# A change to a kernel

A Trainium2 kernel in raw Bass. Each change is traced through the code before it is run; then its result is given, and at the end why.

## The inputs

From the reference program:

~~~python
kernel_name = 'mk_adaln_d2_jaxref_r8_8990a8'
~~~

The reference program's inputs, by name, type and shape:

~~~text
L0_attn_hidden_states: float32 [4, 1024, 128]
L0_attn_Wq: float32 [128, 1024]
L0_attn_Wk: float32 [128, 256]
L0_attn_Wv: float32 [128, 256]
L0_attn_Wo: float32 [1024, 128]
L0_ffn_gate_w: float32 [8, 128]
L0_ffn_w1: float32 [8, 128, 352]
L0_ffn_w2: float32 [8, 176, 128]
L0_c: float32 [4, 128]
L0_wmod: float32 [128, 768]
L1_attn_W_in: float32 [128, 256]
L1_attn_conv_w: float32 [128, 1, 4]
L1_attn_conv_b: float32 [128]
L1_attn_W_xproj: float32 [128, 33]
L1_attn_log_A: float32 [128, 16]
L1_attn_D_param: float32 [128]
L1_attn_W_out: float32 [128, 128]
L1_ffn_router_w: float32 [128, 8]
L1_ffn_w1: float32 [8, 128, 512]
L1_ffn_w2: float32 [8, 512, 128]
L1_ffn_bias: float32 [1, 1, 128]
L1_c: float32 [4, 128]
L1_wmod: float32 [128, 768]
~~~

## The kernel

This version passes the check below. Parts that the changes do not touch are left out, as marked.

~~~python
from contextlib import ExitStack
import numpy as np
import concourse.bass as bass
from concourse import mybir
F32 = mybir.dt.float32
F32R = mybir.dt.float32r
I32 = mybir.dt.int32
BF16 = mybir.dt.bfloat16
ALU = mybir.AluOpType
ACT = mybir.ActivationFunctionType
AX = mybir.AxisListType.X
P = 128
BATCH, SEQ, HID = 4, 1024, 128
TOK = BATCH * SEQ
TILES = TOK // P
TPB = SEQ // P
# ... lines 17 to 29 left out
        self.step, self.n, self.at = step, on.n if on else 0, {}
    def add(self, key):
        self.n += self.step
        self.at[key] = self.n
# ... lines 34 to 40 left out
class Modulation:
    ROOM = 2 * BATCH + 6 * HID + 2 * BATCH * HID
    COLS, GATES = 3, 11
    def __init__(self, nc, ctx, sems, banks, layer, c_t, wmod, mod_t, gate_bc, rows_bc=None, room=None):
        if room is None:
            room = ctx.enter_context(nc.sbuf_tensor(f"mod{layer}", [P, self.ROOM], F32))
        at = 2 * BATCH
# ... lines 48 to 74 left out
    def tensor_rows(self, e):
        for w, j in enumerate((2, 5)):
# ... lines 77 to 80 left out
        if self.rows_bc is not None:
            e.wait_ge(self.done.sem, self.GATES)
            for w, j in enumerate((3, 4)):
# ... lines 84 to 114 left out
def row_stats(e, x, stats, mv, tiles, c):
    for i in tiles:
        st = e.bn_stats(stats[:, i, :], x[:, i, :])
    st.then_inc(c.sem, c.up())
    e.wait_ge(c.sem, c.n)
    for i in tiles:
        st = e.bn_aggr(mv[:, i, :], stats[:, i, :])
    st.then_inc(c.sem, c.up())
class NormSignals:
    def __init__(self, nc, sems):
        self.had_std, self.stats, self.by_pool, self.by_dve, self.turned, self.out_act, self.out_dve = (
            Mark(nc, sems, f"ln_{n}") for n in ("std", "stats", "norm_pool", "norm_dve", "tr", "out_act", "out_dve"))
class Norm:
    def __init__(self, nc, ctx, signals, banks, name, x, mv, mod_t, shift, scale, h_t, ident, eps,
                 rows_bc=None, h=None, score=None):
        def sb(n, shape):
            return ctx.enter_context(nc.sbuf_tensor(f"{n}{name}", shape, F32))
# ... lines 132 to 137 left out
        self.had_std, self.stats, self.turned = signals.had_std, signals.stats, signals.turned
# ... lines 139 to 141 left out
        self.stats.add((name, "rstd")), self.stats.add((name, "nmr"))
# ... lines 143 to 155 left out
    def normed(self, e, i, c):
        e.wait_ge(self.stats.sem, self.stats.at[self.name, "nmr"])
# ... lines 158 to 177 left out
    def vector(self, e):
        e.wait_ge(self.had_std.sem, self.had_std.at[self.name])
        e.reciprocal(self.rstd[:, :], self.std[:, :]).then_inc(self.stats.sem, 1)
        e.wait_ge(self.stats.sem, self.stats.at[self.name, "rstd"])
        e.scalar_tensor_tensor(self.nmr[:, :], self.mv[:, :, 0], -1.0, self.rstd[:, :], ALU.mult, ALU.mult).then_inc(self.stats.sem, 1)
# ... lines 183 to 238 left out
def attention_tensors(nc, ctx, wo):
    def sb(name, shape):
        return ctx.enter_context(nc.sbuf_tensor(name, shape, F32))
# ... lines 242 to 272 left out
NBANK = 6
# ... lines 274 to 290 left out
RUN_OF = {unit: n for n, run in enumerate(RUNS) for unit in run}
def attention_plan():
    order = []
    def spread(steps, start, end):
        total = sum(cost for cost, *_ in steps)
        used = 0.0
        for cost, *together in steps:
            at = used + (MIDDLE * cost if len(together) > 1 else 0.0)
            order.extend((start + (end - start) * at / total, step) for step in together)
            used += cost
    for g in range(GROUPS):
# ... lines 302 to 316 left out
        for j, batch in enumerate(BATCHES):
            for i, unit in enumerate(batch):
# ... lines 319 to 322 left out
            late += [("pv", g) + unit for unit in batch] + [("sum", g, n) for n in dict.fromkeys(RUN_OF[unit] for unit in batch)]
        spread(second, g + S2_START, g + S2_END)
        order.extend((g + S2_END + LATE, step) for step in late)
# ... lines 326 to 331 left out
        elif g % HKV == HKV - 1:
            order.append((g + OUT - 0.001, ("again", g // HKV)))
            for n in range(TPB):
# ... lines 335 to 337 left out
                order.append((at + 0.0199, ("stats", g // HKV, n)))
# ... lines 339 to 341 left out
    for at, step in list(order):
        if step[0] == "s2":
            order.append((at + LAG_EXP2, ("exp2",) + step[1:]))
        elif step[0] == "sum" and RUNS[step[2]][-1][0] == RUNS[step[2]][-1][1] and RUNS[step[2]][-1][0] % 2:
# ... lines 346 to 349 left out
def attention(nc, sems, a, h_t, attn_t, wo, ident, eps, zeros, stats, mv, mod_t, gates, slots_in, sorted_in, slots_zero):
    x = h_t[:, :].rearrange("p (t n) -> p t n", n=HID)
    timed = attention_plan()
    plan = [step for _, step in timed]
    with ExitStack() as ctx:
        def sb(name, shape, dt=F32):
            return ctx.enter_context(nc.sbuf_tensor(name, shape, dt))
        def pb(name, shape):
            return ctx.enter_context(nc.psum_tensor(name, shape, F32))
        def mark(name, step=1):
            return Mark(nc, sems, name, step)
        weights = attention_tensors(nc, ctx, wo)
        wq, wk, wv, wo, cos, sin, mask_f = weights
# ... lines 363 to 380 left out
        mod = Modulation(nc, ctx, sems, [ring[:, (NBANK - 1) * BANK:NBANK * BANK], ps_o[:, :], ps_l[:, :]], 0, a["c_t0"], a["wmod0"],
                         mod_t, gates, room=attn_t[:, :, :, :].rearrange("p k j n -> p (k j n)")[:, 0:Modulation.ROOM])
        gate_bc = gates[0]
        first_in, loaded, late_in, consts, by_pool = (
            sems.enter_context(nc.semaphore(f"attn_{n}")) for n in ("x0", "in", "late", "consts", "zero"))
# ... lines 386 to 412 left out
        bank, before, had, held = {}, {}, [None] * NBANK, [0.0] * NBANK
        had[0:TPB // 4] = [("turn", 0, n) for n in range(TPB // 4)]
        for at, step in timed:
# ... lines 416 to 462 left out
            elif kind == "sum":
# ... lines 464 to 497 left out
        rot_order = {key: i for i, key in enumerate(rot_keys)}
        unit_keys, o_keys, sum_keys = list(s2_pe.at), list(o_norm.at), list(sum_pe.at)
        unit_order = {key: i for i, key in enumerate(unit_keys)}
        o_order = {key: i for i, key in enumerate(o_keys)}
        sum_order = {key: i for i, key in enumerate(sum_keys)}
# ... lines 503 to 521 left out
        def tensor(e):
            mod.tensor_cols(e)
# ... lines 524 to 526 left out
            mod.tensor_rows(e)
            e.wait_ge(loaded, EARLY * 16)
            e.wait_ge(consts, 6)
            for step in plan:
# ... lines 531 to 576 left out
                elif kind == "pv":
                    g, qb, kb = key
                    i = unit_order[key]
                    if kb == 0 and qb % 2 == 0:
                        e.wait_ge(v_copy.sem, v_copy.at[g,])
                        if g == 0 and qb == 0:
                            e.wait_ge(mod.done.sem, mod.GATES)
# ... lines 584 to 593 left out
                elif kind == "sum":
# ... lines 595 to 620 left out
        def vector(e):
# ... lines 622 to 627 left out
            for i in range(TPB):
                st = e.bn_stats(stats[:, i, :], x[:, i, :])
            st.then_inc(x_stats.sem, 1)
            e.wait_ge(x_stats.sem, x_stats.at[0, "bn"])
            for i in range(TPB):
                st = e.bn_aggr(mv[:, i, :], stats[:, i, :])
            st.then_inc(x_stats.sem, 1)
            mod.vector_cols(e)
# ... lines 636 to 641 left out
            for step in plan:
                kind, key = step[0], step[1:]
                if kind == "gates":
                    mod.vector_rows(e)
                elif kind == "xstat":
# ... lines 647 to 649 left out
                    st = e.bn_stats(stats[:, i, :], x[:, i, :])
                    if i == TILES - 1:
                        st.then_inc(x_stats.sem, 1)
                elif kind == "xscale":
                    e.wait_ge(x_stats.sem, x_stats.at[1, "bn"])
                    for i in range(TPB, TILES):
                        st = e.bn_aggr(mv[:, i, :], stats[:, i, :])
# ... lines 657 to 694 left out
                elif kind == "take":
# ... lines 696 to 698 left out
                    if g == 0 and pair == 0:
                        e.wait_ge(mod.done.sem, mod.GATES)
# ... lines 701 to 711 left out
                elif kind == "stats":
                    b, n = key
                    e.wait_ge(added.sem, added.at[key])
                    row_stats(e, x, stats, mv, [b * TPB + n], row_chain)
# ... lines 716 to 719 left out
        def scalar(e):
            mod.scalar(e)
# ... lines 722 to 726 left out
            e.wait_ge(mod.done.sem, mod.COLS)
# ... lines 728 to 832 left out
        def sync(e):
# ... lines 834 to 837 left out
            mod.sync(e)
            load_attention(e, a, weights, x, loaded, late_in)
# ... lines 840 to 895 left out
class FirstChoice:
    def __init__(self, nc, ctx, sems, iota, tri):
        def sb(n, s, dt=F32):
            return ctx.enter_context(nc.sbuf_tensor(f"f_{n}", list(s), dt))
        def sem(n):
            return sems.enter_context(nc.semaphore(f"first_{n}"))
# ... lines 902 to 907 left out
        self.best, self.red, self.base, self.rank, self.late = (sb(n, (P, TPB)) for n in ("best", "red", "base", "rank", "late"))
# ... lines 909 to 955 left out
    def count(self, e, b, bank):
# ... lines 957 to 965 left out
    def place(self, e, b, bank, counted):
# ... lines 967 to 972 left out
        e.tensor_reduce(self.rank[:, :], self.prod[:, :, :].rearrange("p e t -> p t e"), AX, ALU.add).then_inc(c.sem, c.up())
        yield
        e.wait_ge(c.sem, c.n)
        e.tensor_scalar(self.late[:, :], self.rank[:, :], float(CAPACITY), 2.0 * NE * CAPACITY, ALU.is_ge, ALU.mult).then_inc(c.sem, c.up())
        yield
        e.wait_ge(c.sem, c.n)
        e.tensor_tensor(self.late[:, :], self.late[:, :], self.rank[:, :], ALU.add).then_inc(c.sem, c.up())
# ... lines 980 to 982 left out
class SecondChoice:
    def __init__(self, nc, ctx, sems, first):
        def sb(n, s=(P, TILES, NE)):
            return ctx.enter_context(nc.sbuf_tensor(f"d_{n}", list(s), F32))
        def sem(n):
            return sems.enter_context(nc.semaphore(f"slot_{n}"))
        self.first = first
        self.ex, self.left, self.cand = sb("ex", (P, TILES, NE + 1)), sb("left"), sb("cand")
        self.mask, self.upto, self.keep, self.prod = (sb(n, (P, NE, TILES)) for n in ("mask", "upto", "keep", "prod"))
        self.red, self.base, self.rank, self.late, self.sum = (sb(n, (P, TILES)) for n in ("red", "base", "rank", "late", "sum"))
        self.weight = sb("weight", (P, 2, TILES))
        self.ps_rank = ctx.enter_context(nc.psum_tensor("ps_rank", [P, NE, TILES], F32))
        self.kept, self.chosen, self.ranked, self.slotted, self.less_dve, self.ex_act = (
            sem(n) for n in ("keep", "chosen", "rank_pe", "made", "less", "exp"))
        self.chain = Steps(nc, sems, "slot_dve")
    def scalar(self, e):
        e.wait_ge(self.less_dve, 1)
        e.activation(self.ex[:, :, :], self.first.less[:, :, :], ACT.Exp).then_inc(self.ex_act, 1)
    def tensor(self, e):
        e.wait_ge(self.chosen, 2)
        e.matmul(self.ps_rank[:, :, :], self.first.less_one[:, :], self.mask[:, :, :], start=True, stop=False)
        e.matmul(self.ps_rank[:, :, :], self.first.ones[:, :], self.upto[:, :, :], start=False, stop=True).then_inc(self.ranked, 1)
    def vector(self, e):
        c, first, shape, slots = self.chain, self.first, [P, TILES, NE], float(NE * CAPACITY)
        less, left, cand = first.less, self.left, self.cand
        second = less[:, :, NE]
        e.memset(self.keep[:, :, :], 1.0).then_inc(self.kept, 1)
        for b in range(BATCH):
            ts = slice(b * TPB, (b + 1) * TPB)
            e.scalar_tensor_tensor(left[:, ts, :], first.mask[:, b, :, :].rearrange("p e t -> p t e"), -3e38, less[:, ts, 0:NE],
                                   ALU.mult, ALU.add).then_inc(c.sem, c.up())
        e.wait_ge(self.kept, 1)
        e.memset(self.keep[:, :, 0:1], 0.0).then_inc(self.kept, 1)
        e.wait_ge(c.sem, c.n)
        e.tensor_reduce(second, left[:, :, :], AX, ALU.max).then_inc(self.less_dve, 1)
        e.wait_ge(self.less_dve, 1)
        e.tensor_tensor(cand[:, :, :], left[:, :, :], less[:, :, NE:NE + 1].to_broadcast(shape), ALU.is_equal).then_inc(c.sem, c.up())
        e.wait_ge(c.sem, c.n)
        e.tensor_tensor(cand[:, :, :], cand[:, :, :], each(first.no, shape), ALU.add).then_inc(c.sem, c.up())
        e.wait_ge(c.sem, c.n)
        e.tensor_reduce(self.red[:, :], cand[:, :, :], AX, ALU.max).then_inc(c.sem, c.up())
        e.wait_ge(c.sem, c.n)
        e.tensor_tensor(self.mask[:, :, :].rearrange("p e t -> p t e"), each(first.yes, shape), wide(self.red[:, :], shape),
                        ALU.is_equal).then_inc(self.chosen, 1)
        e.wait_ge(self.chosen, 1)
        e.wait_ge(self.kept, 2)
        e.tensor_tensor_scan(self.upto[:, :, :].rearrange("p e t -> p (e t)"), self.keep[:, :, :].rearrange("p e t -> p (e t)"),
                             self.mask[:, :, :].rearrange("p e t -> p (e t)"), 0.0, ALU.mult, ALU.add).then_inc(self.chosen, 1)
        e.tensor_scalar(self.base[:, :], self.red[:, :], -slots, slots, ALU.mult, ALU.add).then_inc(c.sem, c.up())
        e.wait_ge(self.ranked, 1)
        e.tensor_tensor(self.prod[:, :, :], self.ps_rank[:, :, :], self.mask[:, :, :], ALU.mult).then_inc(c.sem, c.up())
        e.wait_ge(c.sem, c.n)
        e.tensor_reduce(self.rank[:, :], self.prod[:, :, :].rearrange("p e t -> p t e"), AX, ALU.add).then_inc(c.sem, c.up())
        e.wait_ge(c.sem, c.n)
        e.tensor_scalar(self.late[:, :], self.rank[:, :], float(CAPACITY), 2.0 * NE * CAPACITY, ALU.is_ge, ALU.mult).then_inc(c.sem, c.up())
        e.wait_ge(c.sem, c.n)
        e.tensor_tensor(self.late[:, :], self.late[:, :], self.rank[:, :], ALU.add).then_inc(c.sem, c.up())
        e.wait_ge(c.sem, c.n)
        e.tensor_tensor(first.slot[:, 1, :], self.late[:, :], self.base[:, :], ALU.add).then_inc(self.slotted, 1)
    def weigh(self, e):
        c = self.chain
        e.wait_ge(self.ex_act, 1)
        e.tensor_reduce(self.sum[:, :], self.ex[:, :, 0:NE], AX, ALU.add).then_inc(c.sem, c.up())
        e.wait_ge(c.sem, c.n)
        e.reciprocal(self.weight[:, 0, :], self.sum[:, :]).then_inc(c.sem, c.up())
        e.wait_ge(c.sem, c.n)
        e.tensor_tensor(self.weight[:, 1, :], self.weight[:, 0, :], self.ex[:, :, NE], ALU.mult).then_inc(c.sem, c.up())
def send(e, first, h, slots_in, k, i, done):
    e.indirect_dma_start(slots_in[k][:, :], bass.IndirectOffsetOnAxis(ap=first.slot[:, k, i:i + 1], axis=0), h[:, i, :], None,
                         bounds_check=E1 * CAPACITY - 1, oob_is_err=False).then_inc(done, 16)
def refine(e, r, var, t, c):
    e.scalar_tensor_tensor(t, var, EPS, r, ALU.add, ALU.mult).then_inc(c.sem, c.up())
    e.wait_ge(c.sem, c.n)
    e.tensor_tensor(t, t, r, ALU.mult).then_inc(c.sem, c.up())
    e.wait_ge(c.sem, c.n)
    e.tensor_scalar(t, t, -0.5, 1.5, ALU.mult, ALU.add).then_inc(c.sem, c.up())
    e.wait_ge(c.sem, c.n)
    e.tensor_tensor(r, r, t, ALU.mult).then_inc(c.sem, c.up())
    e.wait_ge(c.sem, c.n)
NC = E0 * F0 // P
NCHUNK = TOK // BANK
LAG = 2
DENSE = SEQ // BANK
UNITS0 = DENSE * NC
NBLOCK = 2 * TPB + E0
SETS, PAIRS = NBLOCK // 4, NBLOCK // 2
HALF = F0 // 2
def blocks_of(q):
# ... lines 1071 to 1077 stand in the diff
        behind.setdefault(k, []).extend(steps)
    def put_among(q, *steps):
        among.setdefault(q, []).extend(steps)
    for c in range(NC - 3):
        put(c, ("w", c + 3))
    put(0, ("score", 2), ("back", 2), ("ln", 3), ("rows", 0))
    put(1, ("score", 3), ("back", 3), ("rows", 1), ("route", 1))
    for n, at in NORMED_AT.items():
        put(at[0], ("norm", n))
        put(at[1], ("ln", n))
        put(at[2], ("score", n), ("back", n))
    put(3, ("less",))
    put(4, ("flush",), ("rstd", 1), ("exp", 1), ("count", 1))
    put(5, ("flush",), ("weights", 1))
    put(6, ("rank", 1), ("place", 1))
    put(9, ("flush",), ("fine", 1), ("route", 2))
    put(12, ("flush",), ("exp", 2), ("count", 2))
    put(13, ("flush",), ("weights", 2), ("regs", 1))
# ... lines 1096 to 1114 stand in the diff
            if b == 3:
                put_among(k, *pair)
            elif k < UNITS0:
# ... lines 1118 to 1131 stand in the diff
        plan.append(("up", k))
        if k >= LAG:
            plan.append(("down", k - LAG))
        if k == NC + LAG + 1:
            plan.append(("stats", 0))
        plan += behind.get(k, [])
    pairs = (BATCH - 1) * PAIRS
    plan.append(("xt", 0))
    for q in range(pairs):
        plan.append(("sup", q))
        if q < 2:
            plan.append(("down", UNITS0 - LAG + q))
        if q % 2 and q + 1 < pairs:
            plan.append(("xt", q // 2 + 1))
        if q >= 1:
            plan.append(("htr", q - 1))
        if q >= 2:
            plan.append(("dn", q - 2))
        plan += among.get(q, [])
    plan += [("htr", pairs - 1), ("dn", pairs - 2), ("dn", pairs - 1)]
    return plan
def experts(nc, sems, a, x, x_again, attn_t, wo, stats, mv, mod_t, gates, gate, iota, ident, eps, slots_zero, sorted_in, sorted_out, marks, past, slot, h_t, later, later_in,
            cw, w_in, w_tap):
    plan = experts_plan()
    spare = [step for step in plan if step[0] in ("out", "ln", "tr", "up", "mod", "ln2", "tap", "back", "rank", "xt", "htr")]
    turn = {step: i for i, step in enumerate(spare)}
    shift, scale = 3, 4
    pairs = (BATCH - 1) * PAIRS
    with ExitStack() as ctx:
        def sb(n, s, dt=F32):
            return ctx.enter_context(nc.sbuf_tensor(f"e_{n}", s, dt))
        def sem(n):
            return sems.enter_context(nc.semaphore(f"e_{n}"))
        w1 = sb("w1", [P, 2, E0 * F0])
        w_hi, w_lo = (sb(f"w1{n}", [P, 2, E0 * F0], F32R) for n in ("hi", "lo"))
        w2 = sb("w2", [P, NC, HID])
        rows_in, rows = sb("rows_in", [2 * E0, E0 * F0]), sb("rows", [P, E0 * F0], F32R)
        log_var, rstd, nmr = (sb(n, [P, TILES]) for n in ("log_var", "rstd", "nmr"))
        rstd2, nmr2 = (sb(n, [P, TPB]) for n in ("rstd2", "nmr2"))
        xn = [sb(f"xn{i}", [P, 4, HID]) for i in range(2)]
        h = [sb(f"h{i}", [P, BANK]) for i in range(2)]
        h_hi, h_lo = (sb(f"h_{n}", [P, SEQ], F32R) for n in ("hi", "lo"))
        less, ex = sb("less", [P, TILES, E0 + 1]), sb("ex", [P, TILES, E0 + 1])
        no, yes = sb("no", [P, E0]), sb("yes", [P, E0])
        left, cand, prod = (sb(n, [P, TILES, E0]) for n in ("left", "cand", "prod"))
        mask = [sb(f"mask{i}", [P, TILES, E0]) for i in range(2)]
        best, red, w_top, w_next = (sb(n, [P, TILES]) for n in ("best", "red", "w_top", "w_next"))
        combine, comb2 = sb("combine", [P, TILES, E0]), sb("comb2", [P, TILES, 2, E0], F32R)
        comb_t = [sb(f"comb_t{i}", [P, BANK], F32R) for i in range(2)]
        silu = [sb(f"silu{i}", [P, BANK]) for i in range(2)]
        both = [sb(f"both{i}", [P, BANK]) for i in range(2)]
        hid = [sb(f"hid{i}", [P, BANK]) for i in range(4)]
        scaled = [sb(f"scaled{i}", [P, 4, HID]) for i in range(2)]
        xt_hi, xt_lo = ([sb(f"xt_{n}{i}", [P, BANK], F32R) for i in range(2)] for n in ("hi", "lo"))
        sorted_rows = [sb(f"sorted{i}", [P, 4, HID + 1]) for i in range(4)]
        got_rows = w1[:, :, :].rearrange("p s n -> p (s n)")[:, 0:2 * TPB * HID].rearrange("p (k t n) -> p k t n", k=2, n=HID)
        w2s = sb("w2s", [P, 2, E0 * F0])
        room = attn_t[:, :, :, :].rearrange("p k j n -> p (k j n)")[:, 2 * SEQ:2 * SEQ + 4 * TPB * (HID + 1)]
        tok = [[room[:, (2 * i + j) * TPB * (HID + 1):(2 * i + j + 1) * TPB * (HID + 1)].rearrange("p (t n) -> p t n", n=HID + 1)
                for j in range(2)] for i in range(2)]
        landing = attn_t[:, :, :, :].rearrange("p k j n -> p (k j n)")[:, 2 * SEQ:2 * SEQ + TOK].rearrange("p (t n) -> p t n", n=HID)
        tri, ones, less_one = sb("tri", [P, P]), sb("ones", [P, P]), sb("less_one", [P, P])
        both_masks, upto, keep, pos = (sb(n, [P, E0, TPB]) for n in ("both_masks", "upto", "keep", "pos"))
        steps, one, need, end, start = (sb(n, [P, E0]) for n in ("steps", "one", "need", "end", "start"))
        more, picked, slot_f = sb("more", [P, E0, E0]), sb("picked", [P, 2 * TPB, E0]), sb("slot_f", [P, 2 * TPB])
        ranks = sb("ranks", [P, E0 * TPB + E0])
        blocks, over, of_f = sb("blocks", [1, NBLOCK]), sb("over", [1, NBLOCK, E0]), sb("of_f", [1, NBLOCK])
        of = sb("of", [1, BATCH - 1, NBLOCK], I32)
        ct, sct, wm = sb("ct", [P, BATCH]), sb("sct", [P, BATCH]), sb("wm", [P, 6 * HID])
        sign, size = (sb(n, [P, BATCH, HID]) for n in ("sign", "size"))
        ps = ctx.enter_context(nc.psum_tensor("ps_moe0", [P, 7, BANK], F32))
        ps_route = ctx.enter_context(nc.psum_tensor("ps_route0", [P, TILES, E0], F32))
        ps_up = [ps[:, 2 * i:2 * i + 2, :] for i in range(2)]
        ps_c = [ps[:, 4 + i, :] for i in range(2)]
        ps_dn = ps[:, 6, :].rearrange("p (j n) -> p j n", n=HID)
        gate_in, w1_in, w2_in, rows_in_done, mod_in = (sem(f"{n}_in") for n in ("gate", "w1", "w2", "rows", "mod"))
        zeroed, rstd_act, nmr_dve, norm0_dve, norm_pool, ln_pe, h_act, hi_act, lo_pool, w_act, w_pool, rows_dve = (
            sem(n) for n in ("zero", "rstd", "nmr", "norm0", "norm", "ln", "h", "hi", "lo", "w_hi", "w_lo", "rows"))
        score_pe, less_dve, ex_act, comb, mod_silu, mod_pe = (sem(n) for n in ("score", "less", "ex", "comb", "mod_silu", "mod_pe"))
        tr_pe, up0_pe, up1_pe, rep_pe, dn_pe, comb_copy, silu_act, both_dve, hid_dve, scale_dve, add_pool = (
            sem(n) for n in ("tr", "up0", "up1", "rep", "dn", "comb_t", "silu", "both", "hid", "scale", "add"))
        tap_pe, tap_dve = (sem(n) for n in ("tap_pe", "tap"))
# ... lines 1214 to 1224 left out
        rstd2_act, nmr2_dve, norm2_pool, ln2_pe, h2_act = (sem(n) for n in ("rstd2", "nmr2", "norm2", "ln2", "h2"))
        row_chain, route_chain, mod_chain = (Steps(nc, sems, f"e_{n}") for n in ("stats", "route", "mod_dve"))
        PARTS = (slice(0, TILES - TPB), slice(TILES - TPB, TILES))
        phase = {n: p for p, (first, end) in enumerate(PHASES) for n in range(first, end)}
        MOD_READ = (3, 7, 11)
        def spare_read(i):
# ... lines 1231 to 1235 left out
            if kind == "ln2":
# ... lines 1237 to 1239 left out
            if kind == "mod":
                return mod_chain.sem, MOD_READ[n]
            if kind == "tap":
# ... lines 1243 to 1245 left out
            if kind == "rank":
# ... lines 1247 to 1261 left out
        def tensor(e):
            expert = {}
            for step in plan:
                kind = step[0]
                if kind in ("out", "ln", "tr", "mod", "ln2", "tap", "back", "rank", "xt", "htr"):
# ... lines 1267 to 1284 left out
                elif kind == "tap":
# ... lines 1286 to 1289 left out
                elif kind == "ln2":
# ... lines 1291 to 1307 left out
                elif kind == "rank":
# ... lines 1309 to 1313 left out
                elif kind == "regs":
                    b = step[1]
                    e.wait_ge(placed, placed0 + b)
                    _, expert[b] = nc.values_load_multi_w_load_instructions(
                        of[0:1, b - 1, :], engines=[mybir.EngineType.PE], min_val=0, max_val=(E0 - 1) * F0,
                        skip_runtime_bounds_check_because="the table is a count of experts held to at most seven, times the width of one")
# ... lines 1320 to 1361 left out
                elif kind == "mod":
# ... lines 1363 to 1373 left out
                elif kind == "up":
# ... lines 1375 to 1385 left out
                    for m, done in enumerate((up0_pe, up1_pe)):
# ... lines 1387 to 1450 left out
        def weights(e, p):
# ... lines 1452 to 1472 left out
            if p:
# ... lines 1474 to 1477 left out
                for k, w in enumerate((w_top, w_next)):
# ... lines 1479 to 1495 left out
        def count(e, b):
# ... lines 1497 to 1507 left out
        def place(e, b):
            c, ts = route_chain, slice(b * TPB, (b + 1) * TPB)
            rank, total = ranks[:, 0:E0 * TPB].rearrange("p (e t) -> p e t", t=TPB), ranks[:, E0 * TPB:E0 * TPB + E0]
# ... lines 1511 to 1526 left out
            e.scalar_tensor_tensor(pos[:, :, :], per(start[:, :], [P, E0, TPB]), float(P), rank, ALU.mult, ALU.add).then_inc(c.sem, c.up())
# ... lines 1528 to 1563 left out
        def modulation(e, part):
            c = mod_chain
            i = turn["mod", part]
# ... lines 1567 to 1582 left out
        def vector(e):
# ... lines 1584 to 1590 left out
            for step in plan:
# ... lines 1592 to 1602 left out
                elif kind == "rows":
# ... lines 1604 to 1606 left out
                    row_stats(e, x, stats, mv, range(tile, tile + 4), row_chain)
# ... lines 1608 to 1611 left out
                elif kind == "fine2":
                    e.wait_ge(rstd2_act, 2)
                    small.append(fine(e, rstd2[:, :], mv[:, 0:TPB, 1], nmr2[:, :], mv[:, 0:TPB, 0], nmr2_dve))
                elif kind == "flush":
# ... lines 1616 to 1639 left out
                elif kind == "weights":
                    small.append(weights(e, step[1]))
                    if step[1] == 0:
                        between(1000)
                elif kind == "count":
                    small.append(count(e, step[1]))
                elif kind == "place":
# ... lines 1647 to 1650 left out
                    e.tensor_copy(ranks[:, :], ps_c[turn["rank", b] % 2][:, 0:E0 * TPB + E0]).then_inc(rank_read, 1)
                    small.append(place(e, b))
# ... lines 1653 to 1677 left out
                elif kind == "sum":
                    half = step[1]
                    e.wait_ge(add_pool, DENSE + 2 * half + 2)
                    row_stats(e, x, stats, mv, range(TPB + 4 * half, TPB + 4 * half + 4), row_chain)
                elif kind == "mod":
                    modulation(e, step[1])
                elif kind == "tap":
# ... lines 1685 to 1706 left out
                elif kind == "stats":
                    n = step[1]
                    e.wait_ge(add_pool, n + 1)
                    row_stats(e, x, stats, mv, range(4 * n, 4 * n + 4), row_chain)
        def scalar(e):
            e.wait_ge(zeroed, 2)
            for step in plan:
# ... lines 1714 to 1722 left out
                elif kind == "rstd2":
# ... lines 1724 to 1728 left out
                    e.activation(rstd2[:, :], log_var[:, 0:TPB], ACT.Exp, scale=-0.5).then_inc(rstd2_act, 1)
                elif kind == "ln2":
# ... lines 1731 to 1782 left out
                elif kind == "exp":
# ... lines 1784 to 1802 left out
        def gpsimd(e):
# ... lines 1804 to 1812 left out
            for step in plan:
# ... lines 1814 to 1833 left out
                elif kind == "gather":
# ... lines 1835 to 1843 left out
                elif kind == "pull":
# ... lines 1845 to 1855 left out
                elif kind == "gain":
# ... lines 1857 to 1870 left out
                elif kind == "norm2":
# ... lines 1872 to 1874 left out
                    for j in range(4):
                        i = 4 * n + j
                        t = e.tensor_scalar(xn[n][:, j, :], x[:, i, :], rstd2[:, i:i + 1], nmr2[:, i:i + 1], ALU.mult, ALU.add)
# ... lines 1878 to 1895 left out
                elif kind == "down" and step[1] % NC == NC - 1:
                    n = step[1] // NC
                    e.wait_ge(scale_dve, n + 1)
                    e.tensor_tensor(x[:, 4 * n:4 * n + 4, :], x[:, 4 * n:4 * n + 4, :], scaled[n % 2][:, :, :], ALU.add).then_inc(add_pool, 1)
        def sync(e):
            e.wait_ge(slots_zero, 32 + (BATCH - 1) * 16)
            w1_view = w1[:, :, :].rearrange("h s (e f) -> h s e f", e=E0)
            w1_from = a["w1_0"].rearrange("e h (s f) -> h s e f", s=2)
            e.dma_start(gate[:, :], a["gate_w"]).then_inc(gate_in, 16)
            e.dma_start(iota[:, :], a["iota"]).then_inc(gate_in, 16)
            e.dma_start(w1_view[:, 0, :, :], w1_from[:, 0, :, :]).then_inc(w1_in, 16)
            e.dma_start(w1_view[:, 1, :, :], w1_from[:, 1, :, :]).then_inc(w1_in, 16)
            e.dma_start(rows_in[:, :], a["expert_rows"]).then_inc(rows_in_done, 16)
            e.dma_start(w2[:, :, :], a["w2_0"].rearrange("e f n -> (e f) n").rearrange("(c p) n -> p c n", p=P)).then_inc(w2_in, 16)
            for j in range(2):
                e.dma_start(w2s[0:HALF, j, :].rearrange("p (e f) -> p e f", f=F0)[:, :, 0:HID],
                            a["w2_0"][:, j * HALF:(j + 1) * HALF, :].rearrange("e p n -> p e n")).then_inc(w2_in, 16)
            e.dma_start(tri[:, :], a["tri"]).then_inc(mod_in, 16)
            e.dma_start(blocks[:, :], a["blocks"][0:1, :]).then_inc(mod_in, 16)
            e.dma_start(ct[:, :], a["c_t1"]).then_inc(mod_in, 16)
            e.dma_start(wm[:, :], a["wmod1"]).then_inc(mod_in, 16)
            later(e)
            def fetch(n):
                b, at = n // SETS + 1, n % SETS * BANK
                if n % SETS == 0:
                    e.wait_ge(*all_sent(b))
                if n >= 4:
                    e.wait_ge(hid_dve, UNITS0 + 2 * n - 6)
                    e.wait_ge(xt_pe, xt_pe0 + n - 3)
                e.dma_start(rows_of(n)[:, :, :], sorted_in[b - 1][at:at + BANK, :].rearrange("(s p) n -> p s n", p=P)).then_inc(sorted_done[n % 4][0], 16)
            def store(n):
                b, at = n // SETS + 1, n % SETS * BANK
                e.wait_ge(scale_dve, DENSE + 2 * n + 2)
                e.dma_start(sorted_out[b - 1][at:at + BANK, :].rearrange("(s p) n -> p s n", p=P),
                            hid[2 + n % 2][:, :].rearrange("p (j n) -> p j n", n=HID)).then_inc(res_out[n % 2][0], 16)
            sets = (BATCH - 1) * SETS
            for n in range(3):
                fetch(n)
            for n in range(sets):
                if n % SETS == SETS - 2 and n + 2 < sets:
                    fetch(n + 2)
                if n + 3 < sets and (n + 3) % SETS:
                    fetch(n + 3)
                if n:
                    store(n - 1)
            store(sets - 1)
        with nc.Block() as block:
            block.tensor(tensor)
            block.vector(vector)
            block.scalar(scalar)
            block.gpsimd(gpsimd)
            block.sync(sync)
    return got, [(r, base + (BATCH - 1) * SETS // 2 * 16) for r, base in res_out], (sent[1], (BATCH // 2) * 2 * TPB * 16)
FG = P // NST
NG = HID // FG
NC2 = SEQ // BANK
SET = 4
NHC = 6
NDA, AHEAD, NST_BUF = 5, 3, 4
NX, NW = 5, 2
def group_at(i):
    return i % SET * (NG // SET) + i // SET
def scan_plan():
    def prepare(b):
        steps = [[("norm", b, c), ("turn", b, c)] for c in range(NC2)]
        for c in range(NC2):
            taps = [("conv", b, c, j) for j in reversed(range(TAPS))]
            steps += [taps[:2], taps[2:] + [("u", b, c)]]
        steps += [[("z", b, 0), ("z", b, 1), ("table", b)], [("raw", b, 0), ("raw", b, 1), ("soft", b)]]
        steps += [[("rep", b, 0, 0)], [("rep", b, 0, 1), ("delta", b)], [("rep", b, 1, 0), ("delta_b", b)], [("rep", b, 1, 1)]]
        return steps + [[]] * (NG - len(steps))
    first, last = ([("conv", 0, c, j) for j in reversed(range(TAPS))] for c in range(NC2))
    plan = first + [("u", 0, 0)] + last[:2] + [("table", 0), ("raw", 0, 0), ("soft", 0, 0), ("delta", 0, 0)] + last[2:]
    plan += [("u", 0, 1), ("rep", 0, 0, 0), ("delta_b", 0, 0), ("table", 0), ("raw", 0, 1), ("soft", 0, 1), ("delta", 0, 1),
             ("rep", 0, 0, 1), ("delta_b", 0, 1)]
    pend = []
    def summed():
        b, i = pend.pop(0)
        if i % SET == SET - 1:
            plan.append(("sum", b, i // SET))
# ... lines 1976 to 1987 stand in the diff
            plan.append(("group", b, g))
            if (b, g) == (0, 0):
                plan += [("rep", 0, 1, 0), ("rep", 0, 1, 1)]
            pend.append((b, g))
            if len(pend) > 2:
                summed()
            plan += ahead[g] + joined.get(b * NG + g, [])
            if g == NG - 1 and b + 1 < BATCH:
                plan.append(("b_in", b + 1))
            if b == 0 and g == NG - 3:
                plan += [("z", 0, 0), ("z", 0, 1), ("table", 0)]
            if (b, g) == (BATCH - 1, NG - 1):
                plan.append(("end",))
            for past in range(b):
                plan += routed(past, (b - past - 1) * NG + g)
    late, last = BATCH - 2, BATCH - 1
    for at in range(NG, 20):
        plan += routed(late, at)
    while pend:
        summed()
    plan += [("out", last, 0), ("out", last, 1), ("stats", last, 0), ("count", late), ("place", late), ("stats", last, 1), ("rstd3", last)]
    plan += [("back3", late, 0), ("back3", late, 1), ("dev3", last)]
    plan += [("send", late, i) for i in range(TPB)]
    plan += [("norm3", last, 0), ("turn3", last, 0), ("norm3", last, 1), ("turn3", last, 1), ("score", last, 0), ("score", last, 1)]
    return plan + [("choose", last), ("back3", last, 0), ("back3", last, 1), ("count", last), ("place", last)]
def routed(b, at):
    steps = {3: [("out", b, 0)], 4: [("out", b, 1)], 5: [("stats", b, 0)], 6: [("stats", b, 1)], 7: [("rstd3", b)], 9: [("dev3", b)],
             11: [("norm3", b, 0)], 12: [("norm3", b, 1)], 13: [("turn3", b, 0)], 14: [("turn3", b, 1)], 15: [("score", b, 0)],
             16: [("score", b, 1)], 19: [("choose", b)]}
    if b < BATCH - 2:
        steps |= {17: [("back3", b, 0)], 18: [("back3", b, 1)], 22: [("count", b)], 23: [("place", b)]}
        for i in range(TPB):
            steps.setdefault(25 + i * 6 // 7, []).append(("send", b, i))
    return steps.get(at, [])
LATER = 10
def scan_weights(e, a, w_in, weights, loaded):
    w_x, w_out, cw, cb, dp, log_a, fold, gate, tri = weights
    e.dma_start(w_in[:, :], a["w_in"]).then_inc(loaded, 16)
    e.dma_start(w_x[:, :], a["w_xproj"]).then_inc(loaded, 16)
    e.dma_start(gate[:, :], a["router_w"]).then_inc(loaded, 16)
    e.dma_start(tri[:, :], a["tri"]).then_inc(loaded, 16)
    e.dma_start(w_out[:, :], a["w_out"]).then_inc(loaded, 16)
    e.dma_start(cw[:, :], a["conv_w"]).then_inc(loaded, 16)
    e.dma_start(cb[:, :], a["conv_b"]).then_inc(loaded, 16)
    e.dma_start(dp[:, :], a["d_param"]).then_inc(loaded, 16)
    e.dma_start(log_a[:, :], a["log_a"].rearrange("(c n) g -> n c g", n=NST)).then_inc(loaded, 16)
    e.dma_start(fold[:, :], a["fold"].rearrange("(c n) j -> n c j", n=NST)).then_inc(loaded, 16)
def selective_scan(nc, sems, a, u_mem, w_tap, w_in, x, h_t, h, spare, wo, marks, weights, loaded, mod_t, gate_bc, ident, eps,
                   stats, mv, first, slots_in, sent, sorted_out, sorted_slot, back):
    plan = scan_plan()
    got, stored, all_sent = back
    w_x, w_out, cw, cb, dp, log_a, fold, gate, _ = weights
    with ExitStack() as ctx:
        def sb(n, s=(P, SEQ), dt=F32):
            return ctx.enter_context(nc.sbuf_tensor(f"m_{n}", list(s), dt))
        def pb(n, s):
            return ctx.enter_context(nc.psum_tensor(f"m_{n}", s, F32))
        def mark(n, step=1):
            return Mark(nc, sems, f"m_{n}", step, marks.pop())
        def sem(n):
            return sems.enter_context(nc.semaphore(f"m_{n}"))
        w_b, w_c, w_d = sb("w_b", (P, NST, FG)), sb("w_c", (P, NST, FG)), sb("w_d", (P, P))
        a_neg = sb("a_neg", (P, NG))
        log_var, rstd, nmr, log_var3, rstd3, nmr3 = (sb(n, (P, TILES)) for n in ("log_var", "rstd", "nmr", "log_var3", "rstd3", "nmr3"))
        h3_t = [sb(f"h3_t{i}", (P, BANK)) for i in range(2)]
        xn = [sb(f"xn{i}", (P, 4, HID)) for i in range(2)]
        z = [sb(f"z{i}") for i in range(2)]
        u = [sb(f"u{i}") for i in range(2)]
        raw, soft, delta = sb("raw"), sb("soft"), [sb(f"delta{i}") for i in range(2)]
        x_rep = [sb(f"x_rep{i}") for i in range(NX)]
        brep, crep = sb("brep"), [sb(f"crep{i}") for i in range(2)]
        da, st = [sb(f"da{i}") for i in range(NDA)], [sb(f"st{i}") for i in range(NST_BUF)]
        hc = [spare[:, i * SEQ:(i + 1) * SEQ] for i in range(2)] + [sb(f"hc{i}") for i in range(2, NHC)]
        y = wo[:, :, :, :].rearrange("p k j n -> p (k j n)")
        w_gated, diag = sb("w_gated", (P, BATCH, HID)), sb("diag", (P, P))
        ps_y = [pb(f"ps_y{i}", [P, BANK]) for i in range(2)]
        ps_w = [pb(f"ps_w{i}", [P, BANK]) for i in range(NW)]
        ps_b, ps_bu = pb("ps_b", [P, SEQ]), pb("ps_bu", [P, SEQ])
        consts, a_exp, a_ready, rstd_act, nmr_dve, gated_pool, u_out = (
            sem(n) for n in ("const", "a", "a_neg", "rstd", "nmr", "gated", "u_out"))
# ... lines 2068 to 2078 left out
        shared = [step for step in plan if step[0] in ("turn", "z", "raw", "rep", "out", "turn3", "score", "back3", "count", "join") or step[0] == "conv" and step[3] == TAPS - 1]
        turn = {step: i for i, step in enumerate(shared)}
        for step in plan:
# ... lines 2082 to 2105 left out
            elif kind == "sum":
# ... lines 2107 to 2114 left out
        def bank_read(step):
# ... lines 2116 to 2120 left out
            if past[0] == "count":
# ... lines 2122 to 2143 left out
        def tensor(e):
            e.wait_ge(loaded, LATER * 16)
            for step in plan:
# ... lines 2147 to 2212 left out
                elif kind == "count":
                    first.count(e, key[0], counts(bank)).then_inc(w_pe.sem, 1)
                elif kind == "sum":
# ... lines 2216 to 2257 left out
        def vector(e):
# ... lines 2259 to 2275 left out
            for step in plan:
# ... lines 2277 to 2282 left out
                elif kind == "dev1":
                    b, = key
                    small.append(deviations(e, b, rstd, nmr, rstd_act, 2 * b, nmr_dve))
                elif kind == "sums":
# ... lines 2287 to 2289 left out
                    row_stats(e, x, stats, mv, range(tile, tile + 4), row_chain)
# ... lines 2291 to 2293 left out
                elif kind == "place":
                    small.append(first.place(e, *key, counts(ps_w[turn["count", key[0]] % NW]), (w_pe.sem, w_pe.at["count", key[0]])))
                if ended:
                    between(20)
                if kind in ("count", "norm3") or kind == "send" and key[1] == 0 or kind == "norm" and key[0] > 1:
# ... lines 2299 to 2335 left out
                elif kind == "stats":
# ... lines 2337 to 2339 left out
                    row_stats(e, x, stats, mv, range(tile, tile + 4), row_chain)
# ... lines 2341 to 2364 left out
        def scalar(e):
# ... lines 2366 to 2371 left out
            for step in plan:
# ... lines 2373 to 2404 left out
                elif kind == "rstd1":
# ... lines 2406 to 2491 left out
        def gpsimd(e):
# ... lines 2493 to 2497 left out
            for step in plan:
# ... lines 2499 to 2509 left out
                elif kind == "gather":
# ... lines 2511 to 2563 left out
def capacity_experts(nc, sems, a, w_split, w_from, first, second, consts_in, past, x, h, room, old_rows, w2, bias_bc, gate_bc, ident, sent,
# ... lines 2565 to 2571 left out
    with ExitStack() as ctx:
        def sb(n, s, dt=F32):
            return ctx.enter_context(nc.sbuf_tensor(f"c_{n}", s, dt))
        def sem(n):
            return sems.enter_context(nc.semaphore(f"c_{n}"))
# ... lines 2577 to 2588 left out
        gathered0, gathered1 = ([sem(f"gather{k}_{m}") for m in range(2)] for k in range(2))
# ... lines 2590 to 2694 left out
        def gpsimd(e):
# ... lines 2696 to 2707 left out
            def gather(k, i, done):
# ... lines 2709 to 2713 left out
            for m in range(TILES // 4):
# ... lines 2715 to 2720 left out
                for i in range(4 * m, 4 * m + 4):
                    gather(0, i, gathered0[m % 2])
            for r in res_out:
                e.wait_ge(r.sem, r.n + E1 * 16)
            for i in range(TILES):
                if i >= 8 and i % 4 == 0:
                    e.wait_ge(gathered1[i // 4 % 2], i // 8 * 4 * 16)
                gather(1, i, gathered1[i // 4 % 2])
        def sync(e):
# ... lines 2730 to 2740 left out
            for half, (to, taken) in enumerate(w_from):
# ... lines 2742 to 2763 left out
def program(nc, a, out):
    with ExitStack() as sems, ExitStack() as ctx:
        def sb(name, shape, dt=F32):
            return ctx.enter_context(nc.sbuf_tensor(name, shape, dt))
        def sem(name):
            return sems.enter_context(nc.semaphore(name))
# ... lines 2770 to 2774 left out
        stats, mv = sb("stats", [P, TILES, 6]), sb("mv", [P, TILES, 2])
# ... lines 2776 to 2785 left out
        x_again, past, marks = attention(nc, sems, a, first_h, attn_t, wo, ident, eps, zeros, stats, mv, mod_t[0], gates[0], slots_in, sorted_in, slots_zero)
# ... lines 2787 to 2800 left out
        back = experts(nc, sems, a, x, x_again, attn_t, wo, stats, mv, mod_t, gates, gate, iota, ident, eps, slots_zero, sorted_in, sorted_out, marks, past, sorted_slot, h_t,
                lambda e: scan_weights(e, a, w_in, scan_tiles, scan_in), scan_in, scan_tiles[2], w_in, w_tap)
        first, sent = FirstChoice(nc, ctx, sems, iota, scan_tiles[-1]), sem("sent")
        selective_scan(nc, sems, a, u_mem, w_tap, w_in, x, h_t, h, spare, wo, marks, scan_tiles, scan_in, mod_t[1], gates[1][0], ident, eps,
                       stats, mv, first, slots_in, sent, sorted_out, sorted_slot, back)
# ... lines 2806 to 2869 left out
~~~

## The check

Each version is built for the chip and then run in the instruction-level simulator with its race detector on. The run must end, and the outputs must be finite and agree with the reference within bounds. A version can fail by a data race, a semaphore race, a deadlock, NaN or inf, wrong values, a read of memory that it has not written, or a refusal by the build. The simulator fills memory that was never written with NaN and refuses most reads of bytes that still belong to an earlier tile.

## Change 1, to the kernel above

~~~diff
--- before.py
+++ after.py
@@ -1071,7 +1071,7 @@
     return 1 if q % PAIRS == PAIRS - 1 else 2
 PHASES = tuple((DENSE * b, DENSE * (b + 1)) for b in range(BATCH))
 NORMED_AT = {4: (2, 6, 7), 5: (4, 7, 8), 6: (11, 15, 20), 7: (14, 17, 21)}
-SENT_AT = {1: (9, 11, 14, 16), 2: (18, 20, 23, 25), 3: (11, 13, 15, 17)}
+SENT_AT = {1: (9, 11, 14, 16), 2: (18, 20, 23, 25), 3: (9, 11, 13, 15)}
 def experts_plan():
     behind, among = {}, {}
     def put(k, *steps):
@@ -1096,19 +1096,19 @@
     put(14, ("rank", 2), ("place", 2))
     put(18, ("flush",))
     put_among(0, ("route", 3))
-    put_among(3, ("mod", 0))
-    put_among(4, ("stats", 1))
-    put_among(6, ("flush",), ("rstd2",), ("exp", 3), ("count", 3))
-    put_among(7, ("flush",), ("weights", 3))
-    put_among(8, ("rank", 3), ("place", 3), ("regs", 2))
-    put_among(11, ("flush",), ("fine2",))
-    put_among(13, ("mod", 1))
-    put_among(14, ("norm2", 0))
-    put_among(16, ("ln2", 0), ("norm2", 1))
-    put_among(18, ("mod", 2))
-    put_among(19, ("ln2", 1))
+    put_among(2, ("mod", 0))
+    put_among(3, ("stats", 1))
+    put_among(4, ("flush",), ("rstd2",), ("exp", 3), ("count", 3))
+    put_among(5, ("flush",), ("weights", 3))
+    put_among(6, ("flush",), ("rank", 3), ("place", 3), ("fine2",))
+    put_among(8, ("regs", 2))
+    put_among(9, ("flush",))
+    put_among(10, ("mod", 1), ("norm2", 0))
+    put_among(12, ("ln2", 0), ("norm2", 1))
+    put_among(14, ("mod", 2))
+    put_among(15, ("ln2", 1))
+    put_among(16, ("tap", 0))
     put_among(21, ("regs", 3))
-    put_among(28, ("tap", 0))
     for b in range(1, BATCH):
         for m, k in enumerate(SENT_AT[b]):
             pair = ("send", b, 2 * m), ("send", b, 2 * m + 1)
@@ -1118,14 +1118,16 @@
                 put(k, *pair)
             else:
                 put_among(k - UNITS0, *pair)
-    put_among(19, ("gather", 0, 0))
-    put_among(21, ("gather", 0, 1))
-    put_among(23, ("gain", 0, 0), ("gather", 1, 0))
-    put_among(25, ("gain", 0, 1), ("gather", 1, 1))
-    put_among(27, ("sum", 0), ("gain", 1, 0), ("gain", 1, 1))
-    put_among(30, ("sum", 1))
-    for m, q in enumerate((28, 30, 32, 34)):
-        put_among(q, ("pull", m))
+    put_among(17, ("gather", 0, 0))
+    put_among(18, ("gather", 0, 1))
+    put_among(20, ("gather", 1, 0))
+    put_among(21, ("gather", 1, 1))
+    put_among(22, ("gain", 0, 0), ("gain", 0, 1))
+    put_among(23, ("sum", 0))
+    put_among(24, ("gain", 1, 0), ("gain", 1, 1))
+    put_among(26, ("sum", 1))
+    for m in range(4):
+        put_among(27 + m, ("pull", m))
     plan = [("rstd", 0), ("norm", 0), ("norm", 1), ("out", 0), ("ln", 0), ("w", 0), ("score", 0), ("scale", 0), ("ln", 1), ("w", 1), ("score", 1),
             ("route", 0), ("exp", 0), ("out", 1), ("norm", 2), ("norm", 3), ("weights", 0), ("tr", 0), ("tr", 1), ("w", 2), ("ln", 2), ("scale", 1)]
     for k in range(UNITS0):
@@ -1976,12 +1978,17 @@
         if i == NG - 1:
             plan.append(("y", b))
     joined = {}
-    for b, at in ((2, 3), (3, 8)):
+    for b, at in ((2, 3), (3, 12)):
         joined.setdefault(at, []).extend([("join", b, 0), ("join", b, 1)])
         joined.setdefault(at + 2, []).append(("sums", b, 0))
         joined.setdefault(at + 3, []).append(("sums", b, 1))
-        joined.setdefault(at + 5, []).extend([("rstd1", b), ("dev1", b)])
-    plan += [("gather", 3, i) for i in range(2 * TPB)]
+        joined.setdefault(at + 5, []).append(("rstd1", b))
+        joined.setdefault(at + 7, []).append(("dev1", b))
+    for i in range(2 * TPB):
+        if i < 4:
+            plan.append(("gather", 3, i))
+        else:
+            joined.setdefault(i - 5, []).append(("gather", 3, i))
     for b in range(BATCH):
         ahead = prepare(b + 1) if b + 1 < BATCH else [[]] * NG
         for g in range(NG):
~~~

### Trace

1. The diff, hunk by hunk.
 - `SENT_AT[3]`: sends of batch 3 move from among-steps 11, 13, 15, 17 to 9, 11, 13, 15 (`tok`, `sent`).
 - Second hunk: `mod`, `stats 1`, `rstd2`, `exp 3`, `count 3`, `weights 3`, `rank 3`, `place 3`, `fine2`, `norm2`, `ln2` and `tap` move earlier (banks `ps_c`, semaphores `rstd2_act`, `nmr2_dve`, `mod_chain`, `placed`). A `flush` is added at 6; `regs 2` stays at 8.
 - Third hunk: `gather`, `gain`, `sum`, `pull` move earlier and are regrouped (`got_rows` in `w1`, `landing` in `attn_t`, `add_pool`).
 - Fourth hunk, in `scan_plan`: the join of batch 3 moves from slot 8 to 12, `dev1` moves to `at + 7`, and the sixteen `("gather", 3, i)` steps are split between the plan's start and `joined`.

2. Sizes. `E0` is 8, from `(E0 - 1) * F0` and "at most seven". With `TPB` = 8, `NBLOCK` = 24, `SETS` = 6, `PAIRS` = 12 and `pairs` = 36. All among-keys lie in 0..30, below 36, so every key of `among` is reached by `among.get(q, [])`.

3. Sends of batch 3. Could a send precede its slots? `put_among(9, ("flush",))` runs before the `SENT_AT` loop, so the list at 9 is flush, then `send 3 0`, `send 3 1`. `place 3` was appended at 6 and the flush at 9 runs it out on the vector queue. The send's own wait is among the left-out lines. The relation (place, flush, send) is the same three-step shape as 8, 11, 11 before. No cycle appears.

4. `stats 1` at 3. It waits `add_pool` >= 2. The pool posts the second one at `down` with `step[1] % NC == NC - 1`, the last down, placed at q = 1. It precedes among 3 on every queue, so the wait can be met.

5. `rstd2` at 4 and `fine2` at 6. `fine2` waits `rstd2_act` >= 2, posted by the scalar step at 4, after `stats 1` at 3. Does scalar at 4 depend on vector work after 6? `exp 3` follows it, and needs `less` from batch 3's `route` at 0. The vector's flush at 6 stands before the `fine2` wait, and again the flush at 9 finishes `fine`, so `nmr2_dve` arrives before the pool's `norm2 0` at 10.

6. The spare banks. Order of the moved PE users is now `mod 0` (2), `rank 3` (6), `mod 1` (10), `ln2 0` (12), `mod 2` (14), `ln2 1` (15), `tap` (16). `MOD_READ` is keyed by part and the parts stay in order 0, 1, 2. `turn` is recomputed from the plan, so bank parity follows. `ln2 0` needs `norm2 0`, which stands two steps earlier. `tap` at 16 precedes no unmet producer that is printed.

7. `regs 2` at 8 waits `placed0 + 2`, and `place 2` was flushed at behind 18. `regs 3` at 21 waits for `place 3`, flushed at 9, and is used from `sup 24`. Both close.

8. `gather` at 17: it needs batch 1's rows stored, sets 0 to 5. Does the store depend on a step behind the gather? `store(5)` runs at n = 6 of the sync loop after `fetch(9)`, which waits `hid_dve` >= `UNITS0 + 12` (pair 11) and `xt_pe0 + 6`. `dn 11` is at q = 13. All precede 17, so the pool's wait is bounded.

9. `gain` and `sum`. `sum 0` waits `DENSE + 2` = 4 on `add_pool`; gains (0,0) and (0,1) at 22 raise it from 2 to 4, and `sum 0` is at 23. Gains (1,0) and (1,1) at 24 give 6, which `sum 1` at 26 asks for. These close by count.

10. `pull` at 27 to 30 takes batch 2. `store(11)` runs at n = 12 after `fetch(15)`, which waits `hid_dve` >= `UNITS0 + 24`, pair 23; `dn 23` is at q = 25. No cycle. `landing` overlays `room`, so `tok` of the last sends must have been read; the pull's waits are left out, while the gap from the last send (15 to 27) does not by itself order anything. Nothing printed shows it removed.

11. The scan split. `for i in range(2 * TPB)` gives i = 0..15. For i = 0..3 the step goes straight into `plan`. For i = 4 the else branch runs `joined.setdefault(-1, [])`. For i = 5 the key is 0; for i = 10 it is 5; for i = 15 it is 10. The only reader is `plan += ahead[g] + joined.get(b * NG + g, [])`. With b >= 0 and g >= 0, the first key asked is 0 and the last is `4 * NG - 1`. Is -1 ever asked? No: `dict.get` does not wrap as a list index does. The step `("gather", 3, 4)` therefore never enters the plan. Before the change, all sixteen were placed by `plan += [("gather", 3, i) for i in range(2 * TPB)]`.

12. Consequence of fifteen gathers instead of sixteen. Each gather is an indirect DMA of the pool, and a DMA's completion adds 16, so batch 3's completions total 240 where sixteen gathers total 256. The Trainium skill's DMA page states that only the full increment tells that all data landed, so a consumer that combines both choices for all eight tiles has to await all 256. The `join 3` wait lies in left-out lines. If it is a constant such as `2 * TPB * 16`, in the form the neighbouring `(BATCH // 2) * 2 * TPB * 16` uses, it is never met. If it is counted from the plan, the join reads a `landing` tile that no gather filled; `attn_t` has been written before, so the values would be finite and stale.

13. The rest of the fourth hunk. `join 3` at 12 follows the last gather key 10; `sums` at 14 and 15, `rstd1` at 17, `dev1` at 19. Batch 3's norms are prepared during b = 2, from key `2 * NG`, later than 19. For b = 2 they are 3, 5, 6, 8, 10. These do not collide.

14. Weighing. The moved expert steps keep producer before consumer wherever lines are printed. The lost `("gather", 3, 4)` is certain on every schedule, and the tile it should fetch is needed by the join. The likelier form is a wait for the full count of sixteen DMAs that halts at 240, stopping the engine that joins batch 3 and then all that follow it. Stale finite values are the second possibility. The forecast is a hang.

Verdict before the run: it deadlocks (chance of passing: 4 in 100).

### Result

The version deadlocked.

~~~text
DeadlockException: Deadlock detected!
simulate(): machine quiescent with 50 timeline(s) still parked — deadlock:
  core 0 I-19212: parked on SemWait { wait: SyncWait { sync_type: semaphore, id: 136, ant_name: Some("shift_act"), wait_mode: sem_ge_imm, wait_value: Some(62), wait_reg: None }, receive_overhead_ns: 7 }
  core 0 I-20203: parked on SemWait { wait: SyncWait { sync_type: semaphore, id: 193, ant_name: Some("e_got1"), wait_mode: sem_ge_imm, wait_value: Some(384), wait_reg: None }, receive_overhead_ns: 29 }
[cut]
~~~

## Trying a fix

Steps 11 and 12 found it. The wait for 384 on `e_got1` is twenty-four completions of 16, likely its share over three batches; the lost `("gather", 3, 4)` likely leaves 368. `shift_act` at 62 likely only follows; the message is cut. Key `i - 4` restores all sixteen before join 12.

~~~diff
--- before.py
+++ after.py
@@ -1989,5 +1989,5 @@
             plan.append(("gather", 3, i))
         else:
-            joined.setdefault(i - 5, []).append(("gather", 3, i))
+            joined.setdefault(i - 4, []).append(("gather", 3, i))
     for b in range(BATCH):
         ahead = prepare(b + 1) if b + 1 < BATCH else [[]] * NG
~~~

Gathers 4 to 15 now get keys 0 to 11, all of them read by `joined.get`, so sixteen completions can arrive; the last stands one key before `("join", 3, 0)` at 12. No buffer or semaphore is added. The remaining risk is a second fault that the hang hid: a race on the overlaid `landing` or `room` from the earlier pulls, or a left-out wait that assumes another order. The pass is likelier. Chance of passing: 88 in 100.

The patched version passed the check.

The run confirms the lost gather as the deadlock's cause; the patched version was not run on a chip. The patch cures the fault: all sixteen gathers enter the plan. It gives up one key of distance, since the gathers from i = 5 on come a key later and the last stands at 11 before the join at 12. The division of `e_got1` over three batches and the part of `shift_act` were guesses at left-out lines. No run tested the other hunks alone.

## Why change 1 failed

The deciding rule is from the code: a step stored under a key that is never looked up is never issued, and a wait that counts it cannot be met. Before the change one comprehension put all sixteen gathers directly into the plan, so no key could miss its reader. A chip would be harmed too: the Trainium skill's page on debugging hangs lists unsatisfiable semaphore waits as a cause of hangs.

The trace in hindsight. The forecast was right, and step 11 decided it by running i = 4 to key -1 and finding the sole reader.

Step 14 is false in its number: "a wait for the full count of sixteen DMAs that halts at 240". The parked wait asks for a count of 384, not 256. Step 12's 240 and 256 are correct as batch totals, but its constant wait was a guess at left-out lines.

The result settles the choice left open there: a wait that is never met, instead of a join that reads stale data. Steps 3, 9 and 10 rested partly on unprinted waits or increments, and step 13's "later than 19" on the unprinted `NST`. No second fault showed, and the patched version keeps the other moves.

To carry over. When a loop of plan steps is split between a direct append and a dictionary keyed by an offset, compute the key at the first and the last index of the deferred branch and check that the reader asks for every key from one to the other. Then count the issued DMAs against what their semaphore waits expect.
